# A change to a kernel

A Trainium2 kernel in raw Bass for eight cores. Each change is traced through the code before it is run; then its result is given, and at the end why.

## The inputs

From the reference program:

~~~python
kernel_name = 'mk_perceiver_d2_seqx_r8_d35dc0'
~~~

The reference program's inputs, by name, type and shape, before any split over the cores:

~~~text
x: float32 [4, 128, 128]
ctx_1024: float32 [4, 2048, 128]
mask_BxS2_bf1: bool [4, 2048]
L0_xattn_ln_x_g: float32 [128]
L0_xattn_ln_x_b: float32 [128]
L0_xattn_ln_l_g: float32 [128]
L0_xattn_ln_l_b: float32 [128]
L0_xattn_qn_g: float32 [64]
L0_xattn_kn_g: float32 [64]
L0_xattn_Wq: float32 [128, 1024]
L0_xattn_Wkv: float32 [128, 2048]
L0_xattn_Wout: float32 [1024, 128]
L0_xattn_bout: float32 [128]
L0_attn_Wq: float32 [128, 1024]
L0_attn_bq: float32 [1024]
L0_attn_Wk: float32 [128, 1024]
L0_attn_bk: float32 [1024]
L0_attn_Wv: float32 [128, 1024]
L0_attn_bv: float32 [1024]
L0_attn_Wo: float32 [1024, 128]
L0_attn_bo: float32 [128]
L0_attn_W1: float32 [128, 512]
L0_attn_b1: float32 [512]
L0_attn_W2: float32 [512, 128]
L0_attn_b2: float32 [128]
L0_attn_g1: float32 [128]
L0_attn_be1: float32 [128]
L0_attn_g2: float32 [128]
L0_attn_be2: float32 [128]
L0_ffn_Wqkv: float32 [6, 128, 3072]
L0_ffn_q_scale: float32 [6, 64]
L0_ffn_k_scale: float32 [6, 64]
L0_ffn_Wo: float32 [6, 1024, 128]
L0_ffn_ln_g: float32 [6, 128]
L0_ffn_ln_b: float32 [6, 128]
L0_ffn_W1: float32 [6, 128, 682]
L0_ffn_b1: float32 [6, 682]
L0_ffn_W2: float32 [6, 341, 128]
L0_ffn_b2: float32 [6, 128]
L1_xattn_Wq_c: float32 [128, 128]
L1_xattn_bq_c: float32 [128]
L1_xattn_Wk_s: float32 [128, 128]
L1_xattn_bk_s: float32 [128]
L1_xattn_Wv_s: float32 [128, 128]
L1_xattn_bv_s: float32 [128]
L1_xattn_Wq_s: float32 [128, 128]
L1_xattn_bq_s: float32 [128]
L1_xattn_Wk_c: float32 [128, 128]
L1_xattn_bk_c: float32 [128]
L1_xattn_Wv_c: float32 [128, 128]
L1_xattn_bv_c: float32 [128]
L1_xattn_Wg: float32 [128, 256]
L1_xattn_bg: float32 [128]
L1_attn_Wq: float32 [128, 128]
L1_attn_Wk: float32 [128, 128]
L1_attn_Wv: float32 [128, 128]
L1_attn_Wc: float32 [128, 128]
L1_attn_Ltri: float32 [16, 8, 8]
L1_ffn_router_w: float32 [8, 128]
L1_ffn_router_bias: float32 [8]
L1_ffn_sw1: float32 [128, 256]
L1_ffn_sw3: float32 [128, 256]
L1_ffn_sw2: float32 [256, 128]
L1_ffn_ew1: float32 [8, 128, 128]
L1_ffn_ew2: float32 [8, 128, 128]
~~~

## The kernel

This version passes the check below. Parts that the changes do not touch are left out, as marked.

~~~python
from contextlib import ExitStack
import concourse.bass as bass
import numpy as np
from concourse import mybir
from concourse.alu_op_type import AluOpType as ALU
F32 = mybir.dt.float32
BF16 = mybir.dt.bfloat16
F16 = mybir.dt.float16
U8 = mybir.dt.uint8
U32 = mybir.dt.uint32
ACT = mybir.ActivationFunctionType
AX = mybir.AxisListType
P = 128
CORES = 8
BATCHES = 4
B = 1
N = B * P
D = 128
H = 16
DH = 64
INNER = H * DH
PAIRS = INNER // P
CTX = 2048
CT = CTX // P
BANK = 512
# ... lines 26 to 28 left out
        self.eng, self.sem, self.done = eng, sem, 0
    def link(self, ins):
        ins.then_inc(self.sem, 1)
        self.done += 1
        self.eng.wait_ge(self.sem, self.done)
# ... lines 34 to 41 left out
def row(ap, n=P):
    return ap.rearrange("(a d) -> a d", a=1).partition_broadcast(n).rearrange("p a d -> p (a d)")
# ... lines 44 to 46 left out
    def sb(self, name, shape, dt=F32):
        return self.ctx.enter_context(self.nc.sbuf_tensor(f"{self.name}_{name}", shape, dt))
    def ps(self, name, shape, dt=F32):
        return self.ctx.enter_context(self.nc.psum_tensor(f"{self.name}_{name}", shape, dt))
    def sem(self, name):
        return self.nc.alloc_semaphore(f"{self.name}_{name}")
class Norm:
    def __init__(self, s, tiles, mhalf, name="ln"):
        self.nc, self.tiles, self.mhalf = s.nc, tiles, mhalf
# ... lines 56 to 58 left out
    def vector(self, eng, own, src, dst, count, part=None):
        nc = self.nc
        first, end = part or (0, self.tiles)
# ... lines 62 to 67 left out
        nc.vector.tensor_scalar(self.var[:, first:end], self.mv[:, first:end, 1], 1e-5, None, ALU.add).then_inc(self.var_ready, 1)
        eng.wait_ge(self.rstd_ready, count)
        for t in range(first, end):
# ... lines 71 to 73 left out
    def pool(self, eng, count, part=None):
        first, end = part or (0, self.tiles)
        eng.wait_ge(self.var_ready, count)
        self.nc.gpsimd.tensor_tensor(self.rstd[:, first:end], self.var[:, first:end], self.mhalf[:, 0:end - first], ALU.pow).then_inc(self.rstd_ready, 1)
class LinearWeights:
    NF = 4
    ROWS = ("bo", "g1", "be1", "b2", "g2", "be2")
    def __init__(self, s):
# ... lines 82 to 90 stand in the diff
        for w, n in ((self.o, "Wo"), (self.ff2, "W2")):
# ... lines 92 to 97 stand in the diff
    LOADS, CONSTANTS = 8, 3
    def __init__(self, s):
        self.qkv, self.o = s.sb("lt_w_qkv", [P, 2, 3 * INNER]), s.sb("lt_w_o", [P, 2, PAIRS, D])
# ... lines 101 to 104 left out
        self.loaded = [s.sem("lt_loaded0"), s.sem("lt_loaded1")]
    def total(self, layer):
# ... lines 107 to 111 left out
    def load(self, sp, io, layer):
# ... lines 113 to 116 left out
        sp.dma_start(self.qkv[:, u, :], of("Wqkv")).then_inc(self.loaded[u], 16)
        sp.dma_start(self.gains[:, u].rearrange("p a n -> p (a n)"), row(of("gains"))).then_inc(self.loaded[u], 16)
        sp.dma_start(self.cols[:, u, :], of("cols")).then_inc(self.loaded[u], 16)
        sp.dma_start(self.o[:, u, :, :], of("Wo").rearrange("(c p) n -> p c n", p=P)).then_inc(self.loaded[u], 16)
        sp.dma_start(self.ff1[:, u, :], of("W1")).then_inc(self.loaded[u], 16)
        sp.dma_start(self.ff2[:, u, 0:self.FT - 1, :], of("W2")[0:full, :].rearrange("(c p) n -> p c n", p=P)).then_inc(self.loaded[u], 16)
        sp.dma_start(self.ff2[0:self.FF - full, u, self.FT - 1, :], of("W2")[full:self.FF, :]).then_inc(self.loaded[u], 16)
        sp.dma_start(self.row_2[:, u, :], row(of("b2"))).then_inc(self.loaded[u], 16)
# ... lines 125 to 128 left out
        self.gate, self.cols, self.rows = s.sb("ta_w_g", [P, 2, D]), s.sb("ta_cols", [P, 2]), s.sb("ta_rows", [P, 3, D])
        self.causal = {n: s.sb("ca_" + n, [P, D]) for n in ("Wq", "Wk", "Wv", "Wc")}
        self.l_raw, self.l_mask = s.sb("ca_l_raw", [P, D // H]), s.sb("ca_l_mask", [P, D])
        self.before = s.sb("ca_before", [P, P])
# ... lines 133 to 135 left out
        self.loaded = s.sem("late_loaded")
        self.total = 16 * (4 + 1 + 2 + 3 + 4 + 3 + 8)
# ... lines 138 to 164 left out
        self.rows = s.sb("first_vectors", [self.COUNT, D])
        self.loaded = s.sem("vectors_loaded")
        self.total = 16 * (len(self.AFFINE) + 2 * len(self.GAINS))
# ... lines 168 to 178 left out
        self.w_k, self.w_q, self.cols = s.sb("ctx_w_k", [P, D]), s.sb("ctx_w_q", [P, D]), s.sb("ctx_cols", [P, 2])
        self.loaded = s.sem("ctx_w_loaded")
        self.total = 16 * 4
# ... lines 182 to 186 left out
def latent_cross_attention(nc, io, g):
    KT = CT + 1
# ... lines 189 to 191 left out
    RING = 3
    BEHIND = 2
    WARM = (24, 1, 2, 2, 0)
# ... lines 195 to 199 left out
    GROUPS = [range(a, min(a + 4, KT)) for a in range(0, KT, 4)]
    NG = len(GROUPS)
    UNITS = PAIRS * NG
    MAXIMA_AT = {0: (0, 1), 1: (2,), 2: (3, 4)}
    MAXIMA_FIRST = {0: (0,), 1: (1,), 2: (2,), 3: (3, 4)}
    OUT_AT, TOP_AT = NG - 2, NG - 1
    TABLE_AT, MASK_AT = 12, 3
    TERMS = 1 + 4
    with ExitStack() as ctx:
        s = Stage(nc, ctx, "xa")
        w_q = s.sb("w_q", [P, INNER])
        w_kv = s.sb("w_kv", [P, 2 * INNER])
        w_out = s.sb("w_out", [P, PAIRS, D])
        cols = s.sb("cols", [P, 8])
        rows = s.sb("rows", [P, 5, D])
        stat = s.sb("stat", [P, CT + 1, 6])
        mv = s.sb("mv", [P, CT + 1, 2])
        ve = s.sb("ve", [P, CT + 1])
        rstd = s.sb("rstd", [P, CT + 1])
        lat = s.sb("lat", [P, B, D])
        lat_T = s.sb("lat_T", [P, B, P])
        side = g["context"]
        ctx_raw = side.raw
# ... lines 223 to 229 stand in the diff
        keys = s.sb("keys", [P, KT, PAIRS, P])
# ... lines 231 to 261 stand in the diff
        vectors = g["vectors"]
        ctx_in = [s.sem(f"ctx_in{c}") for c in range(4)]
        w_q_in, w_k_in = s.sem("w_q_in"), s.sem("w_k_in")
        mask_in = s.sem("mask_in")
        dve_own, act_own, pool_own = s.sem("dve_own"), s.sem("act_own"), s.sem("pool_own")
        var_ready, rstd_ready = s.sem("var_ready"), s.sem("rstd_ready")
        z_ready, zT_ready, xnT_ready, xn_ready = s.sem("z_ready"), s.sem("zT_ready"), s.sem("xnT_ready"), s.sem("xn_ready")
# ... lines 269 to 273 left out
        over_ready, x_high, x_halved = s.sem("over_ready"), s.sem("x_high"), s.sem("x_halved")
        rough_ready, masked, shift_set, shift_ready, shift_turned, shiftT_ready, mask_in_rows, mask_set = (s.sem(n) for n in
            ("rough_ready", "masked", "shift_set", "shift_ready", "shift_turned", "shiftT_ready", "mask_in_rows", "mask_set"))
# ... lines 277 to 284 stand in the diff
        x_res, ident = g["x_res"], g["ident"]
        block = ctx.enter_context(nc.Block())
        def rough_banks(p, c):
            first = 2 * (c % 3) if p == 0 else 4
            return first, first + 1
        def sim_banks(u):
# ... lines 291 to 296 stand in the diff
            return 2 * (p * NG + c + 1)
        def context(b):
            return io["ctx_1024"][b].rearrange("a (p t) d -> (a p) t d", p=P)
        def mask(b):
            return mask_dram[b].partition_broadcast(P).rearrange("p a n -> p (a n)")
        @block.sync
        def _(sp):
            for c in range(4):
                tiles = slice(4 * c, 4 * c + 4)
# ... lines 306 to 312 stand in the diff
            side.load(sp, io)
            sp.wait_ge(pen_ready, 4)
            sp.wait_ge(shift_set, 3)
            for e in range(2):
                first = e * DH + 1
                for j in range(4):
                    sp.dma_start(mask_rows[first + j:first + j + 1, 0:4, :], pen[0:1, 0:CTX].rearrange("a (c j p) -> a j c p", c=4, j=4)[:, j]).then_inc(mask_in_rows, 16)
                sp.dma_start(mask_rows[first:first + 1, 4, :], pen[0:1, CTX:KEYS]).then_inc(mask_in_rows, 16)
# ... lines 321 to 324 left out
        def _(pool):
# ... lines 326 to 328 left out
            def affine_tokens(t):
                own.link(nc.gpsimd.tensor_tensor(xn[:, t, :], xn[:, t, :], own_rows[:, 0, :], ALU.mult))
                nc.gpsimd.tensor_tensor(xn[:, t, :], xn[:, t, :], own_rows[:, 1, :], ALU.add).then_inc(xn_ready, 1)
            nc.gpsimd.memset(pen[:, CTX:KEYS], 0.0)
            latent = slice(CT, CT + 1)
            for n, tiles in enumerate((latent, slice(0, 4), latent, slice(4, 8), slice(8, 12), slice(12, 16))):
                pool.wait_ge(var_ready, n + 1)
                power(rstd[:, tiles], ve[:, tiles], g["mhalf"][:, 0:tiles.stop - tiles.start]).then_inc(rstd_ready, 1)
            pool.wait_ge(affine_in, AFFINE_KEPT)
            nc.gpsimd.tensor_scalar(bounds[:, :, 0:D], rows[:, 0:4, :], 0.0, None, ALU.max)
            nc.gpsimd.tensor_scalar(bounds[:, :, D], cols[:, 0:4], 0.0, None, ALU.max)
            nc.gpsimd.tensor_scalar(below[:, :, 0:D], rows[:, 0:4, :], 0.0, None, ALU.min)
            own.link(nc.gpsimd.tensor_scalar(below[:, :, D], cols[:, 0:4], 0.0, None, ALU.min))
            own.link(nc.gpsimd.tensor_tensor(bounds[:], bounds[:], below[:], ALU.subtract))
            own.link(nc.gpsimd.tensor_tensor(bound[:], bounds[:, 0:2, :], bounds[:, 2:4, :], ALU.add))
            own.link(nc.gpsimd.tensor_scalar(bound[:, 0, :], bound[:, 0, :], NORM_MAX, None, ALU.mult))
            own.link(nc.gpsimd.tensor_tensor(bound[:, 1, :], bound[:, 0, :], bound[:, 1, :], ALU.add))
            nc.gpsimd.tensor_scalar(bound[:, 1, :], bound[:, 1, :], 2.0 ** -10, 1e-30, ALU.mult, ALU.add).then_inc(bound_ready, 1)
            nc.gpsimd.memset(shift[:], 0.0).then_inc(shift_set, 1)
            own.link(nc.gpsimd.tensor_tensor(tile_of[:], ident[:, 1:5], ident[:, DH + 1:DH + 5], ALU.add))
# ... lines 349 to 355 stand in the diff
                        k = (t - 1) % 2
                        pool.wait_ge(inv_ready, t)
# ... lines 358 to 361 left out
                    if t < NT:
                        pool.wait_ge(sums_ready, t + 1)
# ... lines 364 to 376 stand in the diff
                nc.gpsimd.tensor_tensor(x_halves[:, :, 1, 0:D], xn[:], x_halves[:, :, 0, 0:D], ALU.subtract).then_inc(x_halved, 1)
                for u in range(UNITS):
                    n = len(GROUPS[u % NG]) * P
                    pool.wait_ge(p_high, u + 1)
                    nc.gpsimd.tensor_tensor(p_T[:, u % RING, 1, 1, 0:n], prob[:, u % RING, 1, 0:n], p_T[:, u % RING, 0, 1, 0:n],
                                            ALU.subtract).then_inc(low_odd, 1)
        @block.tensor
        def _(pe):
            def project(b, t):
                if t >= LAG:
                    pe.wait_ge(kn_ready, b * NT + (t - LAG + 1))
                if t == 0:
                    pe.wait_ge(affine_in, AFFINE_KEPT)
# ... lines 390 to 413 left out
            def rough_score(p, c):
                tiles, n = slice(GROUPS[c][0], GROUPS[c][-1] + 1), len(GROUPS[c]) * P
# ... lines 416 to 434 left out
            def score(p, c):
                u = p * NG + c
                if c == 0:
                    pe.wait_ge(shiftT_ready, 2 * (p + 1))
                    if p == 0:
                        pe.wait_ge(mask_set, 1)
                        pe.wait_ge(masked, masked_until(0, NG - 1))
# ... lines 442 to 460 left out
            def gather(u):
                p, c = u // NG, u % NG
                if u == 0:
# ... lines 464 to 482 stand in the diff
                    mm = nc.tensor.transpose(bank[:, 5, e * P:(e + 1) * P], o[:, e, :], ident[:])
                mm.then_inc(o_turned, 1)
            def value(p):
                pe.wait_ge(oT_ready, p + 1)
                for e in range(2):
                    h = 2 * p + e
                    mm = nc.tensor.matmul(bank[half(e), 5, 2 * P:3 * P], w_kv[:, INNER + h * DH:INNER + (h + 1) * DH], o_T[:, e, :],
                                          start=True, stop=True)
                mm.then_inc(v_ready, 1)
            def put_out(pairs):
                pe.wait_ge(att_ready, pairs[-1] + 1)
# ... lines 494 to 497 left out
            def stay_warm(n, at=4):
                for _ in range(n):
                    nc.tensor.matmul(bank[:, at, 0:P], ident[:], ident[:], start=True, stop=True)
            pe.wait_ge(vectors.loaded, vectors.total)
# ... lines 502 to 554 left out
        def _(act):
# ... lines 556 to 567 left out
            def keep_turned(b, t):
                for h in range(2):
                    act.wait_ge(kn_turned, 2 * t + 1 + h)
                    four = slice(4 * h, 4 * h + 4)
                    if t == 0:
                        act.wait_ge(gain_ready, 1)
                        nc.scalar.activation(queries[:, four, :].rearrange("p c k -> p (c k)"), bank[:, 6 + h, :], ACT.Copy,
                                             scale=cols[:, 6:7]).then_inc(kept, 1)
                    else:
                        nc.scalar.copy(keys[:, t - 1, four, :].rearrange("p c k -> p (c k)"), bank[:, 6 + h, :]).then_inc(kept, 1)
            def keep_shift(p):
                act.wait_ge(shift_turned, p + 1)
                if p == 0:
                    act.wait_ge(shift_set, 2)
                for e in range(1 if p == 0 else 2):
                    top = slice(e * DH, e * DH + 1)
                    nc.scalar.copy(shift_T[top, p % 2, :, :], bank[top, 4, 0:P].unsqueeze(1).to_broadcast([1, 4, P])).then_inc(shiftT_ready, 1)
            def exponent(u):
                n = len(GROUPS[u % NG]) * P
                first = sim_banks(u)[0]
                act.wait_ge(sim_ready, u + 1)
                if u >= RING:
                    act.wait_ge(low_even, u - RING + 1)
                    act.wait_ge(low_odd, u - RING + 1)
                nc.scalar.activation(prob[:, u % RING, :, 0:n], bank[:, first:first + 2, 0:n], ACT.Exp, bias=exp_bias, scale=unit).then_inc(exp_ready, 1)
            def keep_prob(u):
                n = len(GROUPS[u % NG]) * P
                act.wait_ge(exp_ready, u + 1)
# ... lines 596 to 604 stand in the diff
            preload(ACT.Sqrt)
# ... lines 606 to 612 stand in the diff
                                 bias=cols[:, 3:4], scale=cols[:, 2:3]).then_inc(latT_ready, 1)
            act.wait_ge(latT_ready, 1)
            nc.scalar.copy(xn_T[:, CTX:KEYS], lat_T[:, 0, :]).then_inc(xnT_ready, 1)
            def keep_context(c):
                act.wait_ge(zT_ready, c + 1)
                nc.scalar.activation(xn_T[:, c * BANK:(c + 1) * BANK], bank[:, 6 + c % 2, :], ACT.Identity,
                                     bias=cols[:, 1:2], scale=cols[:, 0:1]).then_inc(xnT_ready, 1)
            def batch(b):
# ... lines 621 to 629 left out
                act.wait_ge(xn_ready, CT + 1)
                act.wait_ge(proj_ready, NT)
                nc.scalar.copy(x_halves[:, :, 0, 0:D], xn[:]).then_inc(x_high, 1)
                keep_shift(0)
# ... lines 634 to 647 stand in the diff
            batch(B - 1)
        @block.vector
        def _(dve):
            own = Chain(dve, dve_own)
            def statistics(src, tiles, at=0):
                for t in tiles:
                    last = nc.vector.bn_stats(stat[:, at + t, :], src[:, t, :])
                own.link(last)
                for t in tiles:
                    last = nc.vector.bn_aggr(mv[:, at + t, :], stat[:, at + t, :])
                own.link(last)
                every = slice(at + tiles[0], at + tiles[-1] + 1)
                nc.vector.tensor_scalar(ve[:, every], mv[:, every, 1], 1e-5, None, ALU.add).then_inc(var_ready, 1)
            def standardise(src, dst, tiles, rstd_count, signal=None, at=0):
# ... lines 662 to 672 left out
            def invert(b, t):
                dve.wait_ge(root_ready, b * NT + (t + 1))
                nc.vector.reciprocal(inv[:, t % 2, :], root[:, t % 2, :]).then_inc(inv_ready, 1)
# ... lines 676 to 682 left out
            def weigh_gains():
                dve.wait_ge(affine_in, AFFINE_KEPT)
# ... lines 685 to 695 left out
            def mask_part(p, c):
                lo, n = c * BANK, len(GROUPS[c]) * P
                dve.wait_ge(rough_ready, p * NG + c + 1)
                for e in range(2):
                    if p + c > 0:
                        dve.wait_ge(masked, masked_until(p, c) - 3 + e)
                    nc.vector.tensor_tensor_reduce(out=unused[:, e, 0:n], in0=bank[:, rough_banks(p, c)[e], 0:n], in1=pen[:, lo:lo + n], scale=1.0,
                                                   scalar=-3e38, op0=ALU.add, op1=ALU.max, accum_out=mx[:, e, c:c + 1]).then_inc(masked, 1)
            def row_max(p):
                dve.wait_ge(masked, masked_until(p, NG - 1))
                if p == 0:
                    dve.wait_ge(shift_set, 1)
# ... lines 708 to 710 left out
            def keep_low(u):
                n = len(GROUPS[u % NG]) * P
                dve.wait_ge(p_high, u + 1)
                nc.vector.tensor_tensor(p_T[:, u % RING, 1, 0, 0:n], prob[:, u % RING, 0, 0:n], p_T[:, u % RING, 0, 0, 0:n],
# ... lines 715 to 739 stand in the diff
                statistics(ctx_raw, range(4 * c, 4 * c + 4))
            def prepare(c, rstd_count):
                standardise(ctx_raw, z, range(4 * c, 4 * c + 4), rstd_count, signal=z_ready)
            def attention(b):
                for t in range(NT + LAG):
# ... lines 745 to 748 left out
                    if t == 2:
                        dve.wait_ge(mask_in, 16)
# ... lines 751 to 763 left out
                dve.wait_ge(shift_set, 2)
                nc.vector.tensor_copy(shift_T[DH:DH + 1, 0, :, :], bank[DH:DH + 1, 4, 0:P].unsqueeze(1).to_broadcast([1, 4, P])).then_inc(shiftT_ready, 1)
# ... lines 766 to 790 left out
            standardise(lat, lat_n, range(B), 3, at=CT).then_inc(latn_ready, 1)
# ... lines 792 to 801 left out
def linear_attention(nc, io, g):
    NF = 4
    WIDTH = DH + 1
    HALVES = 2
# ... lines 806 to 818 stand in the diff
        k_lin, k_neg, k_exp, k_phi = (s.sb(n, [P, INNER]) for n in ("k_lin", "k_neg", "k_exp", "k_phi"))
        v_one = s.sb("v_one", [P, PAIRS, 2, WIDTH])
        q_pos, q_neg, q_exp, q_phi = (s.sb(n, [P, PAIRS, P]) for n in ("q_pos", "q_neg", "q_exp", "q_phi"))
        kv = s.sb("kv", [P, PAIRS, 2, WIDTH])
        den, o_tok, o_T = s.sb("den", [P, H]), s.sb("o_tok", [P, INNER]), s.sb("o_T", [P, PAIRS, P])
        warm = s.sb("warm", [P, 1])
# ... lines 825 to 831 stand in the diff
            ("klin_ready", "v_ready", "kexp_ready", "kphi_ready", "qpos_ready", "qexp_ready", "qphi_ready"))
        kv_made, kv_first, kv_second, num_ready, o_ready, o_turned, oT_first, oT_second, wo_ready = (s.sem(n) for n in
            ("kv_made", "kv_first", "kv_second", "num_ready", "o_ready", "o_turned", "oT_first", "oT_second", "wo_ready"))
# ... lines 835 to 838 left out
        def part(i):
            return slice(i * BANK, (i + 1) * BANK)
        def sums(n, e):
            m = len(GROUPS[n])
            return bank[e * DH:(e + 1) * DH, SUM_BANK + n, 0:m * 2 * WIDTH].rearrange("p (c e n) -> p c e n", e=2, n=WIDTH)[:, :, e, :]
        def kept(n, e):
# ... lines 845 to 852 stand in the diff
        @block.gpsimd
        def _(pool):
# ... lines 855 to 861 left out
        def _(pe):
            def stay_warm(n):
                for _ in range(n):
                    nc.tensor.matmul(bank[:, WARM_BANK, 0:P], ident[:], ident[:], start=True, stop=True)
# ... lines 866 to 868 left out
            pe.wait_ge(w.loaded, w.total)
            pe.wait_ge(srcT_ready, 1)
            def project_value(i):
                nc.tensor.matmul(bank[:, V_BANK + i, :], src_T[:], w.v[:, part(i)], start=True, stop=True).then_inc(v_proj, 1)
# ... lines 873 to 877 left out
            def sum_up(n):
                pairs = GROUPS[n]
                pe.wait_ge(v_ready, 1 + pairs[-1] // PH)
# ... lines 881 to 888 left out
            project_query(0)
            pe.wait_ge(kexp_ready, HALVES)
# ... lines 891 to 903 stand in the diff
                pe.wait_ge(qphi_ready, 1 + pairs[-1] // PH)
                for j, p in enumerate(pairs):
# ... lines 906 to 908 left out
            for i in range(HALVES):
                for c in range(PH):
                    p = i * PH + c
                    if c == 0:
                        pe.wait_ge(o_ready, 2 + i)
                    mm = nc.tensor.transpose(bank[:, TURN_BANK + i, c * P:(c + 1) * P], o_tok[:, p * P:(p + 1) * P], ident[:])
                mm.then_inc(o_turned, 1)
            for p in range(PAIRS):
                if p % PH == 0:
# ... lines 918 to 924 stand in the diff
            for c in range(NF):
                nc.tensor.matmul(bank[:, F_BANK + c, 0:P], w.ff1[:, c * P:(c + 1) * P], x1_T[:], start=True, stop=True).then_inc(f_proj, 1)
            for c in range(NF):
# ... lines 928 to 934 stand in the diff
            nc.scalar.activation(warm[:], ident[:, 0:1], ACT.Exp)
            act.wait_ge(w.loaded, w.total)
            own.link(nc.scalar.mul(col_nq[:], w.col_q[:], -1.0))
            act.wait_ge(src_turned, 1)
            nc.scalar.copy(src_T[:], bank[:, K_BANK, 0:P]).then_inc(srcT_ready, 1)
            for i in range(HALVES):
                act.wait_ge(klin_ready, i + 1)
                own.link(nc.scalar.activation(k_neg[:, part(i)], k_lin[:, part(i)], ACT.Relu, scale=-1.0))
                nc.scalar.activation(k_exp[:, part(i)], k_neg[:, part(i)], ACT.Exp, scale=-1.0).then_inc(kexp_ready, 1)
            for i in range(HALVES):
# ... lines 945 to 955 left out
                nc.scalar.activation(q_exp[:, half, :], q_neg[:, half, :], ACT.Exp, scale=-1.0).then_inc(qexp_ready, 1)
            act.wait_ge(ones_ready, 1)
            for n in range(len(GROUPS)):
                act.wait_ge(kv_made, n + 1)
                nc.scalar.copy(kept(n, 1), sums(n, 1)).then_inc(kv_second, 1)
            nc.scalar.activation(warm[:], ident[:, 0:1], ACT.Gelu)
            act.wait_ge(o_turned, 1)
            nc.scalar.copy(o_T[:, 0:PH, :].rearrange("p c q -> p (c q)"), bank[:, TURN_BANK, :]).then_inc(oT_first, 1)
            act.wait_ge(x1_turned, 1)
            nc.scalar.copy(x1_T[:], bank[:, XT_BANK, 0:P]).then_inc(x1T_ready, 1)
# ... lines 966 to 969 left out
        def _(dve):
            own = Chain(dve, dve_own)
            norm.vector(dve, own, x_res, src, 1).then_inc(src_ready, 1)
            dve.wait_ge(w.loaded, w.total)
# ... lines 974 to 980 stand in the diff
            def keep_value(i):
                dve.wait_ge(v_proj, i + 1)
                nc.vector.tensor_tensor(v_one[:, i * PH:(i + 1) * PH, :, 0:DH], bank[:, V_BANK + i, :].rearrange("p (c e n) -> p c e n", e=2, n=DH),
                                        row_v[:, part(i)].rearrange("p (c e n) -> p c e n", e=2, n=DH), ALU.add).then_inc(v_ready, 1)
            def query_feature(i):
                dve.wait_ge(qpos_ready, i + 1)
                dve.wait_ge(qexp_ready, i + 1)
                half = slice(i * PH, (i + 1) * PH)
                nc.vector.tensor_tensor(q_phi[:, half, :], q_pos[:, half, :], q_exp[:, half, :], ALU.add).then_inc(qphi_ready, 1)
            def keep_sums(n):
                dve.wait_ge(kv_made, n + 1)
                nc.vector.tensor_copy(kept(n, 0), sums(n, 0)).then_inc(kv_first, 1)
            for i in range(HALVES):
# ... lines 994 to 1008 stand in the diff
                num = bank[:, MEET_BANK + n, 0:m * 2 * WIDTH].rearrange("p (h n) -> p h n", n=WIDTH)
                heads = slice(2 * pairs[0], 2 * (pairs[0] + m))
                own.link(nc.vector.tensor_scalar(den[:, heads], num[:, :, DH], 1e-6, None, ALU.add))
                own.link(nc.vector.reciprocal(den[:, heads], den[:, heads]))
                nc.vector.tensor_tensor(o_tok[:, pairs[0] * P:(pairs[0] + m) * P].rearrange("p (h n) -> p h n", n=DH), num[:, :, 0:DH],
                                        den[:, heads].unsqueeze(2).to_broadcast([P, 2 * m, DH]), ALU.mult).then_inc(o_ready, 1)
            dve.wait_ge(o_turned, 2)
# ... lines 1016 to 1019 left out
            own.link(nc.vector.tensor_tensor(x1[:, 0, :], x1[:, 0, :], rows[:, 1, :], ALU.mult))
            nc.vector.tensor_tensor(x1[:, 0, :], x1[:, 0, :], rows[:, 2, :], ALU.add).then_inc(x1_ready, 1)
# ... lines 1022 to 1028 left out
def local_transformer(nc, io, g):
# ... lines 1030 to 1032 left out
    FF = int(D * 4 * 2 / 3)
# ... lines 1034 to 1037 left out
    GROUPS = 2
    PG = PAIRS // GROUPS
    UNITS = 2 * GROUPS
    WG = PG * P
# ... lines 1042 to 1052 left out
    with ExitStack() as ctx:
# ... lines 1054 to 1068 left out
        p_T = s.sb("p_T", [P, UNITS, PG, P])
        mx = s.sb("mx", [P, UNITS, PG])
        prob = sq
        rsum = s.sb("rsum", [P, GROUPS, 2, PG])
# ... lines 1073 to 1075 left out
        bank = s.ps("bank", [P, 8, BANK])
# ... lines 1077 to 1139 left out
        def _(pe):
# ... lines 1141 to 1146 left out
            for layer in range(LAYERS):
# ... lines 1148 to 1151 left out
                def project(m):
                    first = (m % 2 == 0) * INNER + m // 2 * WG
                    nc.tensor.matmul(bank[:, m, :], xs_T[:], w_qkv[:, u, first:first + WG], start=True, stop=True).then_inc(proj_ready, 1)
                def stay_warm(n, at):
                    for i in range(n):
                        nc.tensor.matmul(bank[:, at, :], ident_b[:], band_b[:].unsqueeze(1).to_broadcast([P, PG, P]), start=True, stop=True)
# ... lines 1158 to 1281 left out
                for c in range(FT):
                    for lin, to in enumerate((GATE_BANK, LIN_BANK)):
                        first = (1 - lin) * FF + c * P
# ... lines 1285 to 1299 left out
        def _(act):
# ... lines 1301 to 1303 left out
            for layer in range(LAYERS):
# ... lines 1305 to 1326 left out
                def keep_prob(j):
                    wait(prob_turned, UNITS, j + 1)
                    nc.scalar.copy(p_T[:, j].rearrange("p c n -> p (c n)"), bank[:, PROB_BANK[j], :]).then_inc(pT_ready, 1)
# ... lines 1330 to 1383 left out
        def _(dve):
# ... lines 1385 to 1390 left out
            for layer in range(LAYERS):
# ... lines 1392 to 1438 left out
                def keep_prob():
                    wait(prob_turned, UNITS, REST + 1)
                    nc.vector.tensor_copy(p_T[:, REST].rearrange("p c n -> p (c n)"), bank[:, PROB_BANK[REST], :]).then_inc(pT_rest, 1)
# ... lines 1442 to 1481 left out
def two_way_attention(nc, ctx, g, bank):
    CK = CTX // BANK
    WARM_BANK, WARM = 0, (1, 6)
# ... lines 1485 to 1487 left out
    w, w_g, cols, rows = late.two_way, late.gate, late.cols, late.rows
# ... lines 1489 to 1492 left out
    prob, p_T = s.sb("prob", [P, CTX]), s.sb("p_T", [P, CT, P])
    tops, sums = s.sb("tops", [P, CK]), s.sb("sums", [P, CK])
    top, bias, psumr, rsum = (s.sb(n, [P, B]) for n in ("top", "bias", "psumr", "rsum"))
# ... lines 1496 to 1513 left out
    def on_pe(pe):
        def stay_warm(n):
            for _ in range(n):
                nc.tensor.matmul(bank[:, WARM_BANK, 0:P], ident[:], ident[:], start=True, stop=True)
# ... lines 1518 to 1581 left out
    def on_act(act):
# ... lines 1583 to 1586 left out
        def keep_prob(c):
            act.wait_ge(p_turned, c + 1)
            nc.scalar.copy(p_T[:, 4 * c:4 * c + 4, :].rearrange("p t q -> p (t q)"), bank[:, c % 2, :]).then_inc(pT_ready, 1)
# ... lines 1590 to 1620 left out
    def on_dve(dve):
        def keep_prob(c):
            dve.wait_ge(p_turned, c + 1)
            nc.vector.tensor_copy(p_T[:, 4 * c:4 * c + 4, :].rearrange("p t q -> p (t q)"), bank[:, c % 2, :]).then_inc(pT_by_dve, 1)
        own = Chain(dve, dve_own)
# ... lines 1626 to 1667 left out
def causal_linear_attention(nc, ctx, g, bank):
# ... lines 1669 to 1671 left out
    XT_BANK, Q_BANK, K_BANK, V_BANK, SUM_BANK, L_BANK, OUT_BANK, WARM_BANK = 0, 1, 2, 3, 4, 6, 7, 7
    WARM = (8, 4)
    s = Stage(nc, ctx, "ca")
    late = g["late"]
    w_q, w_k, w_v, w_c = (late.causal[n] for n in ("Wq", "Wk", "Wv", "Wc"))
    l_raw, l_mask, before = late.l_raw, late.l_mask, late.before
    l_blk, l_T, ll, mix = (s.sb(n, [P, D]) for n in ("l_blk", "l_T", "ll", "mix"))
    norm = Norm(s, 1, g["mhalf"])
    xn, xn_T = s.sb("xn", [P, 1, D]), s.sb("xn_T", [P, P])
# ... lines 1681 to 1683 left out
     k_ready, q_ready, outer_ready, summed, y_ready, y_turned, yT_ready, out_ready) = (s.sem(n) for n in (
        "dve_own", "l_ready", "l_turned", "lT_ready", "ll_made", "ll_ready", "mix_made", "mix_ready", "xn_ready", "xn_turned", "xnT_ready",
        "k_made", "v_made", "q_made", "k_ready", "q_ready", "outer_ready", "summed", "y_ready", "y_turned", "yT_ready", "out_ready"))
# ... lines 1687 to 1692 left out
    def on_pe(pe):
        def stay_warm(n):
            for _ in range(n):
                nc.tensor.matmul(bank[:, WARM_BANK, 0:P], ident[:], ident[:], start=True, stop=True)
# ... lines 1697 to 1734 left out
        own = Chain(dve, dve_own)
# ... lines 1736 to 1752 left out
def mixture_of_experts(nc, ctx, g, bank):
# ... lines 1754 to 1757 left out
    H_BANK, Y_BANK, WARM_BANK = (0, 1), (2, 3), 5
    WARM = (6, 0)
# ... lines 1760 to 1763 left out
    xn, xn_T = (s.sb(n, [P, B, D]) for n in ("xn", "xn_T"))
# ... lines 1765 to 1779 left out
    def on_pe(pe):
        def stay_warm(n):
            for _ in range(n):
                nc.tensor.matmul(bank[:, WARM_BANK, 0:P], ident[:], ident[:], start=True, stop=True)
# ... lines 1784 to 1826 left out
    def on_dve(dve):
        own = Chain(dve, dve_own)
# ... lines 1829 to 1838 left out
        first = own.mark(nc.vector.tensor_tensor(silu[:, 0, :], bank[:, 2, 0:N], silu[:, 0, :], ALU.mult))
# ... lines 1840 to 1881 left out
        bank = Stage(nc, ctx, "last").ps("bank", [P, 8, BANK])
# ... lines 1883 to 1941 left out
def shape_constants():
# ... lines 1943 to 1947 left out
    scale = ((half + f(0.4 * DH)) / f(1.4 * DH))[None, :] ** power[:, None]
    scale = np.concatenate([scale, scale], -1)
# ... lines 1950 to 1990 left out
        own = {f"in_{n}_dram": np.ascontiguousarray(arrays[f"in_{n}_dram"][b:b + 1]) for n in SPLIT}
        of_core.append({**arrays, **own})
    io = {n[3:-5]: nc.dram_tensor(n, a.shape, mybir.dt.from_np(a.dtype), kind="ExternalInput").ap() for n, a in of_core[0].items()}
# ... lines 1994 to 1997 left out
~~~

## The check

Each version is built for the chip and then run in the instruction-level simulator with its race detector on. The run must end, and the outputs must be finite and agree with the reference within bounds. A version can fail by a data race, a semaphore race, a deadlock, NaN or inf, wrong values, a read of memory that it has not written, or a refusal by the build. The simulator fills memory that was never written with NaN and refuses most reads of bytes that still belong to an earlier tile.

## Change 1, to the kernel above

~~~diff
--- before.py
+++ after.py
@@ -82,9 +82,10 @@
         self.q, self.k, self.v = (s.sb("la_w_" + n, [P, INNER]) for n in "qkv")
         self.o, self.ff1, self.ff2 = s.sb("la_w_o", [P, PAIRS, D]), s.sb("la_w_1", [P, self.NF * P]), s.sb("la_w_2", [P, self.NF, D])
         self.rows = s.sb("la_rows", [P, len(self.ROWS), D])
+        self.row_k, self.row_v = s.sb("la_row_k", [P, INNER]), s.sb("la_row_v", [P, INNER])
         self.col_q, self.col_1 = s.sb("la_col_q", [P, PAIRS]), s.sb("la_col_1", [P, self.NF])
         self.loaded = s.sem("la_loaded")
-        self.total = 16 * (6 + 2 + len(self.ROWS))
+        self.total = 16 * (6 + 2 + 2 + len(self.ROWS))
     def load(self, sp, io):
         for w, n in ((self.k, "Wk"), (self.v, "Wv"), (self.q, "Wq"), (self.col_q, "bq"), (self.ff1, "W1"), (self.col_1, "b1")):
             sp.dma_start(w[:], io["L0_attn_" + n]).then_inc(self.loaded, 16)
@@ -92,6 +93,8 @@
             sp.dma_start(w[:], io["L0_attn_" + n].rearrange("(c p) n -> p c n", p=P)).then_inc(self.loaded, 16)
         for j, n in enumerate(self.ROWS):
             sp.dma_start(self.rows[:, j, :], row(io["L0_attn_" + n])).then_inc(self.loaded, 16)
+        for w, n in ((self.row_k, "bk"), (self.row_v, "bv")):
+            sp.dma_start(w[:], row(io["L0_attn_" + n])).then_inc(self.loaded, 16)
 class TransformerWeights:
     FF = int(D * 4 * 2 / 3)
     FT = (FF + P - 1) // P
@@ -223,7 +226,6 @@
         xn = s.sb("xn", [P, KT, D])
         z = xn[:, 0:CT, :]
         xn_T = s.sb("xn_T", [P, KEYS])
-        maskb = s.sb("maskb", [P, CTX], U8)
         pen = s.sb("pen", [P, KEYS])
         ss, root, inv, rn = (s.sb(n, [P, 2, H]) for n in ("ss", "root", "inv", "rn"))
         err = s.sb("err", [P, H])
@@ -231,31 +233,35 @@
         queries = s.sb("queries", [P, PAIRS, P])
         keys_b = keys[:].bitcast(BF16).rearrange("p t c (k a) -> p t c k a", a=2)
         queries_b = queries[:].bitcast(BF16).rearrange("p c (k a) -> p c k a", a=2)
-        gain_rows = s.sb("gain_rows", [P, 2, DH])
         gain = s.sb("gain", [P, 8])
         unit, exp_bias = gain[:, 0:1], gain[:, 1:2]
         prob = s.sb("prob", [P, RING, 2, BANK])
         p_T = s.sb("p_T", [P, RING, 2, 2, BANK], F16)
         unused = w_q[:].bitcast(BF16)[:, 0:2 * BANK].rearrange("p (e n) -> p e n", e=2)
         sq = prob[:].rearrange("p r e n -> p (r e n)")[:, 0:2 * INNER].rearrange("p (a n) -> p a n", a=2)
-        kn = p_T[:].rearrange("p r a e n -> p (r a e n)").bitcast(F32)[:, 0:2 * INNER].rearrange("p (a n) -> p a n", a=2)
+        flat_p, flat_prob = p_T[:].rearrange("p r a e n -> p (r a e n)").bitcast(F32), prob[:].rearrange("p r e n -> p (r e n)")
+        kn = flat_p[:, 0:2 * INNER].rearrange("p (a n) -> p a n", a=2)
+        lat_n = flat_p[:, 2 * INNER:2 * INNER + B * D].rearrange("p (b d) -> p b d", d=D)
+        gain_rows = flat_p[:, 2 * INNER + B * D:2 * INNER + B * D + P].rearrange("p (a d) -> p a d", d=DH)
+        own_rows = flat_prob[:, 2 * INNER:2 * INNER + 2 * D].rearrange("p (a d) -> p a d", d=D)
+        over = flat_prob[:, 2 * INNER + 2 * D:2 * INNER + 3 * D]
         mx = s.sb("mx", [P, 2, NG])
         shift = s.sb("shift", [P, P])
         shift_T = s.sb("shift_T", [P, 2, 4, P], BF16)
         tile_of = s.sb("tile_of", [P, 4])
-        mask_rows = s.sb("mask_rows", [P, NG, P])
-        mask_T = s.sb("mask_T", [P, NG, P], BF16)
+        mask_T = w_q[:].bitcast(BF16)[:, 2 * BANK:2 * BANK + NG * P].rearrange("p (c k) -> p c k", k=P)
         rsum = s.sb("rsum", [P, 2])
         o = s.sb("o", [P, 2, D])
         o_T = s.sb("o_T", [P, 2, P])
         x_halves = s.sb("x_halves", [P, KT, 2, D + 2], F16)
+        flat_x = x_halves[:].rearrange("p t a d -> p (t a d)")
+        mask_rows = flat_x[:, 0:2 * NG * P].bitcast(F32).rearrange("p (c k) -> p c k", k=P)
+        maskb = flat_x[:, 2 * NG * P:2 * NG * P + CTX // 2].bitcast(U8)
         flat_xn = xn_T[:]
         att_T = flat_xn[:, 0:INNER].rearrange("p (c q) -> p c q", q=P)
-        bound, over = s.sb("bound", [P, 2, D + 1]), s.sb("over", [P, D])
+        bound = s.sb("bound", [P, 2, D + 1])
         bounds = keys[:, 0, :, :].rearrange("p c k -> p (c k)")[:, 0:4 * (D + 1)].rearrange("p (a d) -> p a d", a=4)
         below = keys[:, 1, :, :].rearrange("p c k -> p (c k)")[:, 0:4 * (D + 1)].rearrange("p (a d) -> p a d", a=4)
-        own_rows = s.sb("own_rows", [P, 2, D])
-        lat_n = s.sb("lat_n", [P, B, D])
         warm = gain[:, 7:8]
         bank = s.ps("bank", [P, 8, BANK])
         w_in, vectors_turned, affine_in = s.sem("w_in"), s.sem("vectors_turned"), s.sem("affine_in")
@@ -277,8 +283,8 @@
         sums_ready = s.sem("sums_ready")
         sim_ready, exp_ready, p_high, low_even, low_odd = (s.sem(n) for n in
             ("sim_ready", "exp_ready", "p_high", "low_even", "low_odd"))
-        summed, rsum_ready, o_even, o_odd, o_turned, oT_ready, v_ready, att_ready = (s.sem(n) for n in
-            ("summed", "rsum_ready", "o_even", "o_odd", "o_turned", "oT_ready", "v_ready", "att_ready"))
+        summed, rsum_ready, o_ready, o_turned, oT_ready, v_ready, att_ready = (s.sem(n) for n in
+            ("summed", "rsum_ready", "o_ready", "o_turned", "oT_ready", "v_ready", "att_ready"))
         latn_ready, latT_turned, latT_ready = s.sem("latn_ready"), s.sem("latT_turned"), s.sem("latT_ready")
         y_ready, x_ready = s.sem("y_ready"), s.sem("x_ready")
         mask_dram = io["mask_BxS2_bf1"]
@@ -291,6 +297,8 @@
             return 2 * (u % 2), 2 * (u % 2) + 1
         def half(e):
             return slice(e * DH, (e + 1) * DH)
+        def sums_of(p):
+            return bank[:, 6 + p % 2, :].rearrange("p (e n) -> p e n", e=2)
         def maxima_at(p):
             return MAXIMA_FIRST if p == 0 else MAXIMA_AT
         def masked_until(p, c):
@@ -306,7 +314,7 @@
                 sp.dma_start(ctx_raw[:, tiles, :], context(slice(0, 1))[:, tiles, :]).then_inc(ctx_in[c], 16)
             sp.dma_start(w_q[:], io["L0_xattn_Wq"]).then_inc(w_q_in, 16)
             sp.dma_start(w_kv[:, 0:INNER], io["L0_xattn_Wkv"][:, 0:INNER]).then_inc(w_k_in, 16)
-            sp.dma_start(maskb[:], mask(slice(0, 1))).then_inc(mask_in, 16)
+            sp.dma_start(maskb, mask(slice(0, 1))).then_inc(mask_in, 16)
             sp.dma_start(w_kv[:, INNER:], io["L0_xattn_Wkv"][:, INNER:]).then_inc(w_in, 16)
             sp.dma_start(w_out[:], io["L0_xattn_Wout"].rearrange("(c p) n -> p c n", p=P)).then_inc(w_in, 16)
             sp.dma_start(rows[:, 4, :], row(io["L0_xattn_bout"])).then_inc(w_in, 16)
@@ -349,7 +357,7 @@
             for k in range(2):
                 last = nc.gpsimd.tensor_copy(shift_T[:, k, :, :], tile_of[:].unsqueeze(2).to_broadcast([P, 4, P]))
             last.then_inc(shift_set, 1)
-            nc.gpsimd.memset(mask_rows[:], 1.0).then_inc(shift_set, 1)
+            nc.gpsimd.memset(mask_rows, 1.0).then_inc(shift_set, 1)
             for b in range(B):
                 for t in range(NT + 1):
                     if t >= 1:
@@ -364,13 +372,13 @@
                         nc.gpsimd.tensor_scalar(ss[:, t % 2, :], ss[:, t % 2, :], 1e-16, None, ALU.max).then_inc(ss_ready, 1)
                     if t == TABLE_AT:
                         pool.wait_ge(mask_in_rows, 16 * 10)
-                        nc.gpsimd.tensor_copy(mask_T[:], mask_rows[:]).then_inc(mask_set, 1)
+                        nc.gpsimd.tensor_copy(mask_T, mask_rows).then_inc(mask_set, 1)
                     if t == 2:
                         pool.wait_ge(zT_ready, 4)
                         pool.wait_ge(over_ready, 1)
                     if 2 <= t < CT + 2:
                         affine_tokens(t - 2)
-                nc.gpsimd.tensor_tensor(xn[:, CT, :], lat[:, 0, :], over[:], ALU.mult).then_inc(xn_ready, 1)
+                nc.gpsimd.tensor_tensor(xn[:, CT, :], lat[:, 0, :], over, ALU.mult).then_inc(xn_ready, 1)
                 pool.wait_ge(xn_ready, CT + 1)
                 nc.gpsimd.memset(x_halves[:, :, 0, D:D + 1], 1.0)
                 pool.wait_ge(x_high, 1)
@@ -464,19 +472,17 @@
                     pe.wait_ge(x_halved, 1)
                 pe.wait_ge(low_even, u + 1)
                 pe.wait_ge(low_odd, u + 1)
-                if c == 0 and p > 0:
-                    pe.wait_ge(o_even, p)
-                    pe.wait_ge(o_odd, p)
+                if c == 0 and p > 1:
+                    pe.wait_ge(o_ready, p - 1)
                 for j, t in enumerate(GROUPS[c]):
                     for e in range(2):
                         for i, (x_half, p_half) in enumerate(((0, 0), (1, 0), (0, 1))):
                             n = D + 1 if x_half == 0 else D
-                            mm = nc.tensor.matmul(bank[:, 6 + e, 0:n], p_T[:, u % RING, p_half, e, j * P:(j + 1) * P], x_halves[:, t, x_half, 0:n],
-                                                  start=(t == 0 and i == 0), stop=(t == KT - 1 and i == 2))
+                            mm = nc.tensor.matmul(sums_of(p)[:, e, 0:n], p_T[:, u % RING, p_half, e, j * P:(j + 1) * P], x_halves[:, t, x_half, 0:n],
+                                                  start=(t == 0 and i == 0 and e == 0), stop=(t == KT - 1 and i == 2 and e == 1))
                 mm.then_inc(summed, 1)
             def turn_gathered(p):
-                pe.wait_ge(o_even, p + 1)
-                pe.wait_ge(o_odd, p + 1)
+                pe.wait_ge(o_ready, p + 1)
                 if p + 2 < PAIRS:
                     pe.wait_ge(masked, masked_until(p + 2, NG - 1))
                 for e in range(2):
@@ -596,9 +602,6 @@
                 if u >= RING:
                     act.wait_ge(summed, u - RING + 1)
                 nc.scalar.copy(p_T[:, u % RING, 0, :, 0:n], prob[:, u % RING, :, 0:n]).then_inc(p_high, 1)
-            def keep_gathered(p):
-                act.wait_ge(rsum_ready, p + 1)
-                nc.scalar.activation(o[:, 0, :], bank[:, 6, 0:D], ACT.Copy, scale=rsum[:, 0:1]).then_inc(o_even, 1)
             def keep_out_turned(p):
                 act.wait_ge(o_turned, p + 1)
                 nc.scalar.activation(o_T[:].rearrange("p e q -> p (e q)"), bank[:, 5, 0:2 * P], ACT.Copy, scale=bound[:, 1, D:D + 1]).then_inc(oT_ready, 1)
@@ -606,7 +609,7 @@
             act.wait_ge(vectors_turned, 1)
             nc.scalar.copy(cols[:, 0:vectors.COUNT], bank[:, 1, 2 * P:2 * P + vectors.COUNT]).then_inc(affine_in, 1)
             nc.scalar.copy(rows[:, 0:4, :].rearrange("p a d -> p (a d)"), bank[:, 0, :]).then_inc(affine_in, 1)
-            nc.scalar.copy(gain_rows[:], bank[:, 1, 0:2 * P].rearrange("p (a d) -> p a d", a=2)[:, :, 0:DH]).then_inc(affine_in, 1)
+            nc.scalar.copy(gain_rows, bank[:, 1, 0:2 * P].rearrange("p (a d) -> p a d", a=2)[:, :, 0:DH]).then_inc(affine_in, 1)
             act.wait_ge(affine_in, AFFINE_KEPT)
             act.wait_ge(latT_turned, 1)
             nc.scalar.activation(lat_T[:].rearrange("p b t -> p (b t)"), bank[:, 5, 0:N], ACT.Identity,
@@ -634,14 +637,11 @@
                 for u in range(UNITS):
                     p, c = u // NG, u % NG
                     exponent(u)
-                    keep_prob(u)
-                    if c == BEHIND - 1 and p > 0:
-                        keep_gathered(p - 1)
                     if c == OUT_AT and p > 0:
                         keep_out_turned(p - 1)
+                    keep_prob(u)
                     if c == TOP_AT and p + 1 < PAIRS:
                         keep_shift(p + 1)
-                keep_gathered(PAIRS - 1)
                 keep_out_turned(PAIRS - 1)
             for c in range(4):
                 keep_context(c)
@@ -715,25 +715,25 @@
                                         ALU.subtract).then_inc(low_even, 1)
             def normalise_gathered(p):
                 dve.wait_ge(summed, NG * (p + 1))
-                nc.vector.reciprocal(rsum[:], bank[:, 6:8, D]).then_inc(rsum_ready, 1)
+                nc.vector.reciprocal(rsum[:], sums_of(p)[:, :, D]).then_inc(rsum_ready, 1)
                 dve.wait_ge(rsum_ready, p + 1)
                 if p > 0:
                     dve.wait_ge(o_turned, p)
-                nc.vector.tensor_scalar(o[:, 1, :], bank[:, 7, 0:D], rsum[:, 1:2], None, ALU.mult).then_inc(o_odd, 1)
+                nc.vector.tensor_tensor(o[:], sums_of(p)[:, :, 0:D], rsum[:].unsqueeze(2).to_broadcast([P, 2, D]), ALU.mult).then_inc(o_ready, 1)
             def attend(p):
                 dve.wait_ge(v_ready, p + 1)
                 nc.vector.tensor_copy(att_T[:, p, :], bank[:, 5, 2 * P:3 * P]).then_inc(att_ready, 1)
             def affine():
                 dve.wait_ge(affine_in, AFFINE_KEPT)
-                own.link(nc.vector.tensor_tensor(lat[:], lat_n[:], rows[:, 2:3, :].to_broadcast([P, B, D]), ALU.mult))
+                own.link(nc.vector.tensor_tensor(lat[:], lat_n, rows[:, 2:3, :].to_broadcast([P, B, D]), ALU.mult))
                 nc.vector.tensor_tensor(lat[:], lat[:], rows[:, 3:4, :].to_broadcast([P, B, D]), ALU.add)
             def bound_tokens():
                 dve.wait_ge(bound_ready, 1)
-                own.link(nc.vector.reciprocal(over[:], bound[:, 1, 0:D]))
-                nc.vector.tensor_tensor(own_rows[:], rows[:, 0:2, :], over[:].unsqueeze(1).to_broadcast([P, 2, D]), ALU.mult).then_inc(over_ready, 1)
+                own.link(nc.vector.reciprocal(over, bound[:, 1, 0:D]))
+                nc.vector.tensor_tensor(own_rows, rows[:, 0:2, :], over.unsqueeze(1).to_broadcast([P, 2, D]), ALU.mult).then_inc(over_ready, 1)
             def mask_penalty(c):
                 tiles = slice(4 * c, 4 * c + 4)
-                nc.vector.tensor_scalar(pen[:, c * BANK:(c + 1) * BANK].rearrange("a (t p) -> a t p", p=P), maskb[:].rearrange("a (p t) -> a t p", p=P)[:, tiles, :],
+                nc.vector.tensor_scalar(pen[:, c * BANK:(c + 1) * BANK].rearrange("a (t p) -> a t p", p=P), maskb.rearrange("a (p t) -> a t p", p=P)[:, tiles, :],
                                         1.0, BIG, ALU.subtract, ALU.mult).then_inc(pen_ready, 1)
             def measure(c):
                 dve.wait_ge(ctx_in[c], 16)
@@ -806,13 +806,13 @@
     PH = PAIRS // HALVES
     GROUPS = [range(0, 3), range(3, 6), range(6, PAIRS)]
     K_BANK, V_BANK, Q_BANK, SUM_BANK, MEET_BANK, TURN_BANK = 0, 2, 4, 0, 3, 6
-    WARM = (5, 4, 9, 8)
+    WARM = (5, 9, 8)
     WO_BANK, XT_BANK, F_BANK, Y_BANK, WARM_BANK = 0, 1, 2, 6, 7
     with ExitStack() as ctx:
         s = Stage(nc, ctx, "la")
         w = g["linear"]
         rows = w.rows
-        row_k, row_v = s.sb("row_k", [P, INNER]), s.sb("row_v", [P, INNER])
+        row_k, row_v = w.row_k, w.row_v
         col_nq = s.sb("col_nq", [P, PAIRS])
         norm = Norm(s, 1, g["mhalf"])
         src, src_o, src_T = s.sb("src", [P, 1, D]), s.sb("src_o", [P, D]), s.sb("src_T", [P, P])
@@ -825,7 +825,7 @@
         h, x1, x1_T, x1_2, res = s.sb("h", [P, 1, D]), s.sb("x1", [P, 1, D]), s.sb("x1_T", [P, P]), s.sb("x1_2", [P, D]), s.sb("res", [P, D])
         f_T = s.sb("f_T", [P, NF, P])
         bank = s.ps("bank", [P, 8, BANK])
-        row_k_in, row_v_in, dve_own, act_own = s.sem("row_k_in"), s.sem("row_v_in"), s.sem("dve_own"), s.sem("act_own")
+        dve_own, act_own = s.sem("dve_own"), s.sem("act_own")
         ones_ready, src_ready, src_turned, srcT_ready, k_proj, v_proj, q_proj = (s.sem(n) for n in
             ("ones_ready", "src_ready", "src_turned", "srcT_ready", "k_proj", "v_proj", "q_proj"))
         klin_ready, v_ready, kexp_ready, kphi_ready, qpos_ready, qexp_ready, qphi_ready = (s.sem(n) for n in
@@ -845,8 +845,6 @@
             return kv[e * DH:(e + 1) * DH, GROUPS[n][0]:GROUPS[n][-1] + 1, e, :]
         @block.sync
         def _(sp):
-            sp.dma_start(row_k[:], row(io["L0_attn_bk"])).then_inc(row_k_in, 16)
-            sp.dma_start(row_v[:], row(io["L0_attn_bv"])).then_inc(row_v_in, 16)
             g["transformer"].load_constants(sp, io)
             for layer in range(2):
                 g["transformer"].load(sp, io, layer)
@@ -891,13 +889,12 @@
             project_value(0)
             pe.wait_ge(v_ready, 1)
             project_query(1)
+            pe.wait_ge(qexp_ready, 1)
+            project_value(1)
             pe.wait_ge(ones_ready, 1)
             sum_up(0)
-            pe.wait_ge(qexp_ready, 1)
-            project_value(1)
             sum_up(1)
             sum_up(2)
-            stay_warm(WARM[1])
             for n, pairs in enumerate(GROUPS):
                 pe.wait_ge(kv_first, n + 1)
                 pe.wait_ge(kv_second, n + 1)
@@ -918,7 +915,7 @@
                     pe.wait_ge((oT_first, oT_second)[p // PH], 1)
                 mm = nc.tensor.matmul(bank[:, WO_BANK, 0:D], o_T[:, p, :], w.o[:, p, :], start=(p == 0), stop=(p == PAIRS - 1))
             mm.then_inc(wo_ready, 1)
-            stay_warm(WARM[2])
+            stay_warm(WARM[1])
             pe.wait_ge(x1_ready, 1)
             nc.tensor.transpose(bank[:, XT_BANK, 0:P], x1[:, 0, :], ident[:]).then_inc(x1_turned, 1)
             pe.wait_ge(x1T_ready, 1)
@@ -928,7 +925,7 @@
                 pe.wait_ge(f_ready, c + 1)
                 mm = nc.tensor.matmul(bank[:, Y_BANK, 0:D], f_T[:, c, :], w.ff2[:, c, :], start=(c == 0), stop=(c == NF - 1))
             mm.then_inc(y_ready, 1)
-            stay_warm(WARM[3])
+            stay_warm(WARM[2])
         @block.scalar
         def _(act):
             own = Chain(act, act_own)
@@ -974,7 +971,6 @@
             dve.wait_ge(src_ready, 1)
             nc.vector.tensor_tensor(src_o[:], src[:, 0, :], rows[:, 0, :], ALU.add)
             nc.vector.tensor_tensor(res[:], x_res[:, 0, :], rows[:, 5, :], ALU.add)
-            dve.wait_ge(row_k_in, 16)
             for i in range(HALVES):
                 dve.wait_ge(k_proj, i + 1)
                 nc.vector.tensor_tensor(k_lin[:, part(i)], bank[:, K_BANK + i, :], row_k[:, part(i)], ALU.add).then_inc(klin_ready, 1)
@@ -994,15 +990,14 @@
                 dve.wait_ge(kexp_ready, i + 1)
                 nc.vector.scalar_tensor_tensor(out=k_phi[:, part(i)], in0=k_lin[:, part(i)], scalar=0.0, in1=k_exp[:, part(i)],
                                                op0=ALU.max, op1=ALU.add).then_inc(kphi_ready, 1)
-            dve.wait_ge(row_v_in, 16)
             dve.wait_ge(ones_ready, 1)
             keep_value(0)
             query_feature(0)
             keep_value(1)
             keep_sums(0)
+            query_feature(1)
             keep_sums(1)
             keep_sums(2)
-            query_feature(1)
             for n, pairs in enumerate(GROUPS):
                 dve.wait_ge(num_ready, n + 1)
                 m = len(pairs)
~~~

### Trace

1. Diff in order.
 - `LinearWeights`: `row_k`, `row_v` become resident; `total` gains 2; `load` gains two DMAs.
 - xa buffers: `maskb`, `mask_rows` become views of `x_halves`; `mask_T` of `w_q`; `lat_n`, `gain_rows` of `p_T`; `own_rows`, `over` of `prob`.
 - `o_even`, `o_odd` become `o_ready`; `sums_of(p)` puts both heads of a pair in bank 6 + p%2.
 - `[:]` dropped on several operands.
 - `gather`: new wait, new start and stop flags. `turn_gathered`: one wait.
 - ACT: `keep_gathered` gone; `keep_out_turned` before `keep_prob`.
 - DVE: normalising in one `tensor_tensor`.
 - la: own row DMAs and two waits gone; `WARM` has three entries; PE order and DVE order changed.

2. Weight count. The DMAs are 6 + 2 + 6 + 2 = 16, so `loaded` ends at 256; `total` = 16*(6+2+2+6) = 256. The removed `dve.wait_ge(row_k_in, 16)` covered `row_k`. DVE has `dve.wait_ge(w.loaded, w.total)` earlier in the same stream, before the `k_lin` adds and before `keep_value`. Both rows are therefore loaded before the first read.

3. Space. New resident bytes per partition: 2 × 4096 = 8192. Removed from xa: 2048 + 512 + 2560 + 1280 + 512 + 1024 + 512 = 8448. xa shrinks by 256 bytes; la swaps 8192 for 8192. The scope of `LinearWeights` in later stages is in left-out lines, so no total can be formed there.

4. View extents. `p_T` as fp32 is 3·2·2·512/2 = 3072 words: `kn` 0–2047, `lat_n` 2048–2175, `gain_rows` 2176–2303. `prob` is 3072: `sq` 0–2047, `own_rows` 2048–2303, `over` 2304–2431. `x_halves` is 17·2·130 = 4420 halves; NG = 5, so `mask_rows` takes 0–1279 (640 floats) and `maskb` 1280–2303 (2048 bytes). `w_q` as bf16 is 2048: `unused` 0–1023, `mask_T` 1024–1663. None overlaps its siblings, and offsets and row lengths divide for each bitcast.

5. Does `exponent(2)`, the first writer of `prob` slot 2 (words 2048–3071), overtake readers of `own_rows` or `over`? The readers are Pool's `affine_tokens` and the latent multiply, which increment `xn_ready` to 17. ACT has `act.wait_ge(xn_ready, CT + 1)` in `batch` before the unit loop. DVE's own read of `over` is behind `over_ready`, which Pool awaited at t = 2. Closed.

6. Same for `p_T` slot 2, first written by `keep_prob(2)`. `lat_n` is read by PE for `latT_turned`, which ACT awaited before `lat_T`, and by DVE's `affine`, whose multiply is `own.link`ed ahead of the later DVE work behind `over_ready`. `gain_rows` is read for `gain`, and ACT waits `gain_ready` in `keep_turned` at t = 0. All precede unit 2.

7. `x_halves` is written by Pool's ones memset, ACT's copy and Pool's subtract, all after `xn_ready` 17. `maskb` is read by `mask_penalty`; SP waits `pen_ready` 4 before the `mask_rows` DMAs; Pool waits `16 * 10` at t = 12 and then copies `mask_rows` to `mask_T`. The DMAs are 2·(4+1) = 10, so 160 means all landed. That copy precedes the `affine_tokens` of t = 12 to 17 on Pool, whose increments ACT needs. So DVE's reads, the DMAs and Pool's read are all ahead of ACT's copy. Can Pool's own memset overtake its copy across Q7 cores? Each core handles its own partitions in both instructions, and a `pool.wait_ge(xn_ready, CT + 1)` stands between. After that every column that `gather` reads, 0..128 of half 0 and 0..127 of half 1, is rewritten.

8. `mask_T` over `w_q`: could PE still read `w_q`? Pool writes at t = 12, after `sums_ready` 13, which follows the projection at t = 12; the latent tile, kept into `queries`, is t = 0. PE runs matmuls in program order. The body of `project` is left out, but `unused` already overwrites `w_q` words. PE reads `mask_T` after `mask_set`. `unused` ends at element 1023, below it.

9. PSUM accumulation. First trip, p = 0, t = 0: e = 0, i = 0 has start and clears the bits of bank 6, then i = 1, 2 add. Next e = 1, i = 0 has no start: columns 256–384 have clear bits, so the matmul overwrites. The Trainium skill's PSUM page allows this form: first flag only on the first matmul in the bank, later groups on disjoint columns. At t = 1 both heads add; at t = 16, e = 1, i = 2 stops. Column 128 of each head holds the sum of weights. No later start falls inside a pair.

10. Bank reuse. p = 0 fills 6, p = 1 fills 7 (earlier content read by ACT before; the u == 0 waits are kept, and the old code wrote both banks there), p = 2 refills 6 after `o_ready` ≥ 1, which is pair 0's multiply; DVE's reciprocal is earlier in its FIFO. p = 7 waits `o_ready` 6, meaning pair 5, same bank 7. DVE reads bank 6 only after `summed` 5(p+1), while PE is on 7. No same-bank overlap.

11. Normalising: `tensor_tensor` takes one PSUM input, one SBUF broadcast, SBUF output, shapes [128,2,128]; legal on VectorE. `rsum_ready` p+1 guards the read of `rsum`; `dve.wait_ge(o_turned, p)` guards `o`, now for both heads. `turn_gathered` waits `o_ready` p+1, after the only writer.

12. ACT reorder: does `keep_out_turned(p-1)` before `keep_prob(5p+3)` close a cycle? It needs the turn of pair p-1, hence `summed` 5p, needing weights through unit 5p-1, all kept earlier on ACT. The turn also needs the maxima of pair p+1, scheduled by `MAXIMA_AT` at c ≤ 2. What newly waits is `keep_low(5p+3)`, `low_odd` and `gather(5p+3)`, which with BEHIND = 2 falls at step 5p+5. The exact PE and DVE loop lines are left out; the constants put the turn near c = 3, ahead of that gather.

13. la PE: `project_value(1)` writes bank 3 after `qexp_ready` 1, now before `ones_ready` and `sum_up(0)`. `sum_up(1)` waits `v_ready` 2, so DVE has read bank 3 before the meeting product reuses it. DVE: `keep_value(1)` needs `v_proj` 2, whose needs are `query_feature`-independent. `query_feature(1)` before `keep_sums(1)` needs `qexp_ready` 2; ACT makes it before its `kv_made` waits, from `project_query(1)`, which PE issues before the sums. No cycle. `WARM` indices 1 and 2 match 9 and 8 as before.

14. Forecast: every alias traced ends before its host is written, and the counts agree. The riskiest new access is the second head's group without a start in the shared bank; the bit-clearing by the first matmul closes it. The residue is the hidden loop placement of the turn and the later-stage space. A pass is expected.

Verdict before the run: it passes the check (chance of passing: 85 in 100).

### Result

The version passed the check. It also gave the right result on a Trainium2 chip.

## Why change 1 passed

A near version failed with a data race:

~~~text
PsumBankConflict: PSUM bank conflict (core 0): PE WRITE(xa_bank) and the earlier DVE READ(xa_bank) both use PSUM bank 6, partitions 0-31, and nothing orders them: the earlier instruction is DVE instruction #194 and engine PE is only synchronized with DVE instructions through #193.
Prior Instruction I-3210 : DVE Reciprocal wait:S[xa_summed]>=5 out=[dt.float32@xa_rsum_set:[[2, 128], [1, 2]]] in=[dt.float32@xa_bank_set+3200:[[4096, 128], [512, 2]]]  update:S[xa_rsum_ready]++1
[cut]
~~~

From that version to this one (the hunks that bear on the fault; 3 others are left out):

~~~diff
--- before.py
+++ after.py
@@ -298,6 +298,6 @@
         def half(e):
             return slice(e * DH, (e + 1) * DH)
-        def sums_at(p):
-            return p % 2 * (BANK // 2)
+        def sums_of(p):
+            return bank[:, 6 + p % 2, :].rearrange("p (e n) -> p e n", e=2)
         def maxima_at(p):
             return MAXIMA_FIRST if p == 0 else MAXIMA_AT
@@ -474,17 +474,14 @@
                 pe.wait_ge(low_odd, u + 1)
                 if c == 0 and p > 1:
-                    pe.wait_ge(o_even, p - 1)
-                    pe.wait_ge(o_odd, p - 1)
-                first = sums_at(p)
+                    pe.wait_ge(o_ready, p - 1)
                 for j, t in enumerate(GROUPS[c]):
                     for e in range(2):
                         for i, (x_half, p_half) in enumerate(((0, 0), (1, 0), (0, 1))):
                             n = D + 1 if x_half == 0 else D
-                            mm = nc.tensor.matmul(bank[:, 6 + e, first:first + n], p_T[:, u % RING, p_half, e, j * P:(j + 1) * P], x_halves[:, t, x_half, 0:n],
-                                                  start=(t == 0 and i == 0), stop=(t == KT - 1 and i == 2))
+                            mm = nc.tensor.matmul(sums_of(p)[:, e, 0:n], p_T[:, u % RING, p_half, e, j * P:(j + 1) * P], x_halves[:, t, x_half, 0:n],
+                                                  start=(t == 0 and i == 0 and e == 0), stop=(t == KT - 1 and i == 2 and e == 1))
                 mm.then_inc(summed, 1)
             def turn_gathered(p):
-                pe.wait_ge(o_even, p + 1)
-                pe.wait_ge(o_odd, p + 1)
+                pe.wait_ge(o_ready, p + 1)
                 if p + 2 < PAIRS:
                     pe.wait_ge(masked, masked_until(p + 2, NG - 1))
@@ -725,11 +716,9 @@
             def normalise_gathered(p):
                 dve.wait_ge(summed, NG * (p + 1))
-                if p > 0:
-                    dve.wait_ge(o_even, p)
-                nc.vector.reciprocal(rsum[:], bank[:, 6:8, sums_at(p) + D]).then_inc(rsum_ready, 1)
+                nc.vector.reciprocal(rsum[:], sums_of(p)[:, :, D]).then_inc(rsum_ready, 1)
                 dve.wait_ge(rsum_ready, p + 1)
                 if p > 0:
                     dve.wait_ge(o_turned, p)
-                nc.vector.tensor_scalar(o[:, 1, :], bank[:, 7, sums_at(p):sums_at(p) + D], rsum[:, 1:2], None, ALU.mult).then_inc(o_odd, 1)
+                nc.vector.tensor_tensor(o[:], sums_of(p)[:, :, 0:D], rsum[:].unsqueeze(2).to_broadcast([P, 2, D]), ALU.mult).then_inc(o_ready, 1)
             def attend(p):
                 dve.wait_ge(v_ready, p + 1)
~~~

The easiest place to break was PSUM banks 6 and 7 while `gather` of one pair overlaps the DVE reads of the previous pair. `sums_of(p)` puts both heads of pair p in bank 6 + p%2, so pair 1's matmuls write bank 7 while DVE's reciprocal and `tensor_tensor` read bank 6. Pair 2 returns to bank 6 only behind `pe.wait_ge(o_ready, p - 1)`, that is `o_ready` ≥ 1, incremented by pair 0's multiply, which DVE runs after the reciprocal.

The near version kept one bank per head, `bank[:, 6 + e, first:first + n]`, and alternated only halves of it through `sums_at(p)`. Its reciprocal read both banks (`bank[:, 6:8, ...]`). Its wait was likewise for `p - 1`, under `p > 1`, so PE's writes for pair 1 met pair 0's reads in the same bank. The message names that: the DVE Reciprocal waiting `xa_summed` >= 5, which is pair 0, against a PE write in bank 6. Its PE instruction is cut; among the printed PE lines of the pair loop only `gather` writes bank 6, and from pair 2 on its wait for `o_odd` covers that Reciprocal, which leaves pair 1's gather. The rule, from the PSUM page and the message, is that two engines must be ordered per bank and quadrant; disjoint columns do not help.

Sharing a bank while both heads' groups are open then takes a single start per pair, given by `e == 0` in the start flag.

The trace in hindsight. The forecast was right. Step 10 decided it, with step 9 for the single start. Step 13 holds on a recount: GROUPS[1] ends at pair 5 and PH = 4, so `1 + pairs[-1] // PH` is 2; `sum_up(0)`, which waits only for 1, writes bank 0, so bank 3 stays safe. Steps 8 and 12 rested partly on left-out lines: the body of `project` and the PE and DVE unit loops. The run settles both, and the space doubt of step 3; the chip run gave the right result as well.

To carry over. When PSUM double-buffering lets the next group start before the previous one is read, check that the two use different banks, not only different columns; when two groups that are open at once share a bank and quadrant, check that only the first matmul there carries start.
